# A change to a kernel

A Trainium2 kernel in Tile. Each change is traced through the code before it is run; then its result is given, and at the end why.

## The inputs

The reference program's inputs, by name, type and shape:

~~~text
L0_attn_x: float32 [4, 1024, 1024]
L0_attn_Wq: float32 [1024, 1024]
L0_attn_Wv: float32 [1024, 1024]
L0_attn_Wg: float32 [1024, 1024]
L0_attn_Wo: float32 [1024, 1024]
L0_attn_beta: float32 [16]
L0_attn_ln_g: float32 [1024]
L0_attn_ln_b: float32 [1024]
L0_ffn_router_w: float32 [64, 1024]
L0_ffn_w1: float32 [64, 384, 1024]
L0_ffn_v1: float32 [64, 384, 1024]
L0_ffn_w2: float32 [64, 384, 1024]
~~~

## The kernel

This version passes the check below.

~~~python
from contextlib import ExitStack
import concourse.bass as bass
import concourse.tile as tile
from concourse import mybir
from concourse._compat import with_exitstack
from concourse.masks import make_identity
F32 = mybir.dt.float32
I32 = mybir.dt.int32
AF = mybir.ActivationFunctionType
ALU = mybir.AluOpType
AX = mybir.AxisListType
PSUM = bass.MemoryType.PSUM
DRAM = bass.MemoryType.DRAM
P = 128
B, S, D = 4, 1024, 1024
NTOK = B * S
KD = D // P
KH = KD // 2
SH = S // 2
NM = SH // P
E, K, F, C = 64, 8, 384, 128
KF = F // P
ROW = D + E
NROW = NTOK + C
EPS = 1e-5
EXP_MIN = -87.3
TAKEN = -1.0e30
NSLOT = 7
BLOCKS = ((0, 0), (1, 0), (1, 1), (0, 1))
def left_sums(eng, t):
    eng.tensor_tensor(t[:, 4], t[:, 3], t[:, 2], ALU.add)
    eng.tensor_tensor(t[:, 5], t[:, 4], t[:, 0], ALU.subtract)
    eng.tensor_tensor(t[:, 3], t[:, 0], t[:, 3], ALU.subtract)
    eng.tensor_tensor(t[:, 6], t[:, 1], t[:, 5], ALU.subtract)
def right_sums(eng, blocks, new):
    t3 = blocks["T3"] = new("T3")
    eng.tensor_tensor(t3, blocks["B22"], blocks["B12"], ALU.subtract)
    t1 = blocks["T1"] = blocks.pop("B12")
    eng.tensor_tensor(t1, t1, blocks["B11"], ALU.subtract)
    t2 = blocks["T2"] = new("T2")
    eng.tensor_tensor(t2, blocks["B22"], t1, ALU.subtract)
    t4 = blocks["T4"] = new("T4")
    eng.tensor_tensor(t4, blocks["B21"], t2, ALU.subtract)
def product(nc, psum, pool, lhs, blocks, c11, c12, c22, name):
    def acc(ps, slot, right, start, stop):
        for k in range(KH):
            nc.tensor.matmul(
                ps,
                lhsT=lhs[:, slot, k, :],
                rhs=blocks[right][:, k, :],
                start=start and k == 0,
                stop=stop and k == KH - 1,
                skip_group_check=True,
            )
    def copied(ps, part):
        t = pool.tile([P, SH], F32, tag="sc", name=f"sc{part}_{name}")
        nc.scalar.copy(t, ps)
        return t
    a = psum.tile([P, SH], F32, tag="a", name=f"pa_{name}")
    acc(a, 0, "B11", True, True)
    s1 = copied(a, 1)
    b = psum.tile([P, SH], F32, tag="b", name=f"pb_{name}")
    acc(b, 1, "B21", True, True)
    nc.vector.tensor_tensor(c11, b, s1, ALU.add)
    c = psum.tile([P, SH], F32, tag="c", name=f"pc_{name}")
    acc(c, 4, "T1", True, True)
    s5 = copied(c, 5)
    acc(a, 5, "T2", False, True)
    s2 = copied(a, 2)
    acc(c, 6, "B22", False, True)
    nc.vector.tensor_tensor(c12, c, s2, ALU.add)
    acc(a, 3, "T3", False, True)
    nc.vector.tensor_tensor(c22, a, s5, ALU.add)
    acc(a, 2, "T4", False, True)
    return a
@with_exitstack
def kernel_body(
    ctx: ExitStack,
    tc: tile.TileContext,
    x: bass.AP,
    wq: bass.AP,
    wv: bass.AP,
    wg: bass.AP,
    wo: bass.AP,
    beta: bass.AP,
    ln_g: bass.AP,
    ln_b: bass.AP,
    router: bass.AP,
    w1: bass.AP,
    v1: bass.AP,
    w2: bass.AP,
    out: bass.AP,
):
    nc = tc.nc
    const = ctx.enter_context(tc.tile_pool(name="const", bufs=1))
    dram = ctx.enter_context(tc.tile_pool(name="dram", bufs=1, space=DRAM))
    rows = dram.tile([NROW, ROW], F32, name="rows")
    gated = dram.tile([B, NM, P, 4, KH, P], F32, name="gated")
    wsum = dram.tile([3, NM, P, NSLOT, KH, P], F32, name="wsum")
    ident = const.tile([P, P], F32, name="ident")
    make_identity(nc, ident)
    idx = const.tile([P, E], I32, name="idx")
    attn_and_routing(
        tc, const, ident, rows, gated, wsum, idx, x, (wv, wq, wg), beta, ln_g, ln_b, router, out
    )
    experts_and_output(tc, ident, rows, gated, idx, wo, w1, v1, w2, out)
@with_exitstack
def attn_and_routing(
    ctx, tc, const, ident, rows, gated, wsum, idx, x, wvqg, beta, ln_g, ln_b, router, out
):
    nc = tc.nc
    xpool = ctx.enter_context(tc.tile_pool(name="x", bufs=4))
    quarter = ctx.enter_context(tc.tile_pool(name="quarter", bufs=8))
    wpool = ctx.enter_context(tc.tile_pool(name="attn_w", bufs=2))
    one = ctx.enter_context(tc.tile_pool(name="one", bufs=1))
    line = ctx.enter_context(tc.tile_pool(name="line", bufs=5))
    scratch = ctx.enter_context(tc.tile_pool(name="scratch", bufs=4))
    small = ctx.enter_context(tc.tile_pool(name="small", bufs=2))
    ps_p = ctx.enter_context(tc.tile_pool(name="ps_p", bufs=2, space=PSUM))
    ps_t = ctx.enter_context(tc.tile_pool(name="ps_t", bufs=1, space=PSUM))
    ps_r = ctx.enter_context(tc.tile_pool(name="ps_r", bufs=1, space=PSUM))
    lam = one.tile([P, KD], F32, name="lam")
    nc.scalar.dma_start(out=lam, in_=beta)
    nc.scalar.activation(lam, lam, AF.Sigmoid)
    g_sb = one.tile([P, KD], F32, name="g_sb")
    nc.scalar.dma_start(out=g_sb, in_=ln_g)
    b_sb = one.tile([P, KD], F32, name="b_sb")
    nc.scalar.dma_start(out=b_sb, in_=ln_b)
    r_sb = one.tile([P, KD, E], F32, name="r_sb")
    nc.scalar.dma_start(out=r_sb, in_=router)
    eps = one.tile([P, 1], F32, name="eps")
    nc.gpsimd.memset(eps, EPS)
    mean_w = one.tile([P, P], F32, name="mean_w")
    nc.gpsimd.memset(mean_w, 1.0 / D)
    zero = line.tile([P, D], F32, tag="line", name="zero")
    nc.vector.memset(zero, 0.0)
    nc.gpsimd.dma_start(out=rows[NTOK:NROW, 0:D], in_=zero)
    nc.gpsimd.dma_start(out=rows[NTOK:NROW, D:ROW], in_=zero[:, 0:E])
    nc.gpsimd.dma_start(out=out[NTOK:NROW, :], in_=zero)
    key_i = line.tile([E, S], I32, tag="line", name="key_i")
    nc.gpsimd.iota(key_i, pattern=[[-B, S]], base=0, channel_multiplier=0)
    key0 = one.tile([E, S], F32, name="key0")
    nc.vector.tensor_copy(key0, key_i)
    best = one.tile([E, C], F32, name="best")
    nc.vector.memset(best, 0.0)
    quarters = {}
    sels = {}
    def prep(b, h):
        blocks = quarters.setdefault(b, {})
        xs = []
        mv = small.tile([P, NM, 2], F32, tag="mv", name=f"mv_{b}_{h}")
        for j in range(NM):
            t = xpool.tile([P, D], F32, tag="x", name=f"x_{b}_{h}_{j}")
            r0 = b * S + h * SH + j * P
            nc.sync.dma_start(out=t, in_=x[r0 : r0 + P, :])
            st = small.tile([P, 2, 6], F32, tag="st", name=f"st_{b}_{h}_{j}")
            for i in range(2):
                nc.vector.bn_stats(st[:, i, :], t[:, i * 512 : (i + 1) * 512])
            nc.vector.bn_aggr(mv[:, j, :], st)
            xs.append(t)
        rs = small.tile([P, NM], F32, tag="rs", name=f"rs_{b}_{h}")
        nc.scalar.activation(rs, mv[:, :, 1], AF.Sqrt, bias=eps)
        nc.vector.reciprocal(rs, rs)
        for i in range(2):
            blocks[f"B{i + 1}{h + 1}"] = quarter.tile(
                [P, KH, SH], F32, tag="quarter", name=f"xT_{b}_{h}_{i}"
            )
        for j, t in enumerate(xs):
            nc.vector.tensor_scalar(
                t, t, mv[:, j, 0:1], rs[:, j : j + 1], ALU.subtract, ALU.mult
            )
            r0 = b * S + h * SH + j * P
            nc.gpsimd.dma_start(out=rows[r0 : r0 + P, 0:D], in_=t)
            for i in range(2):
                pt = ps_t.tile([P, KH, P], F32, tag="t", name=f"pt_{b}_{h}_{j}_{i}")
                for k in range(KH):
                    c = i * KH + k
                    nc.tensor.transpose(pt[:, k, :], t[:, c * P : (c + 1) * P], ident)
                nc.scalar.copy(blocks[f"B{i + 1}{h + 1}"][:, :, j * P : (j + 1) * P], pt)
    def route(b, h):
        blocks = quarters[b]
        lg = ps_r.tile([P, NM, E], F32, tag="r", name=f"lg_{b}_{h}")
        for i in range(2):
            for j in range(NM):
                for k in range(KH):
                    nc.tensor.matmul(
                        lg[:, j, :],
                        lhsT=blocks[f"B{i + 1}{h + 1}"][:, k, j * P : (j + 1) * P],
                        rhs=r_sb[:, i * KH + k, :],
                        start=(i == 0 and j == 0 and k == 0),
                        stop=(i == 1 and j == NM - 1 and k == KH - 1),
                        skip_group_check=True,
                    )
        wide = [P, NM, E]
        mx = small.tile([P, NM], F32, tag="mx", name=f"mx_{b}_{h}")
        nc.vector.tensor_reduce(mx, lg, AX.X, ALU.max)
        sh = small.tile(wide, F32, tag="sh", name=f"sh_{b}_{h}")
        nc.vector.tensor_tensor(sh, lg, mx.unsqueeze(2).to_broadcast(wide), ALU.subtract)
        nc.vector.tensor_scalar(sh, sh, EXP_MIN, None, ALU.max)
        sel = small.tile(wide, F32, tag="sel", name=f"sel_{b}_{h}")
        for j in range(NM):
            top = small.tile([P, K], F32, tag="top", name=f"top_{b}_{h}_{j}")
            nc.vector.max(top, sh[:, j, :])
            nc.vector.match_replace(sel[:, j, :], top, sh[:, j, :], TAKEN)
        nc.vector.tensor_tensor(sel, sel, sh, ALU.is_lt)
        nc.scalar.activation(sh, sh, AF.Exp)
        nc.vector.tensor_tensor(sh, sh, sel, ALU.mult)
        sm = small.tile([P, NM], F32, tag="sm", name=f"sm_{b}_{h}")
        nc.vector.tensor_reduce(sm, sh, AX.X, ALU.add)
        nc.vector.reciprocal(sm, sm)
        nc.vector.tensor_tensor(sh, sh, sm.unsqueeze(2).to_broadcast(wide), ALU.mult)
        r0 = b * S + h * SH
        nc.gpsimd.dma_start(
            out=rows[r0 : r0 + SH, D:ROW].rearrange("(j p) e -> p j e", p=P), in_=sh
        )
        sels[b, h] = sel
    def take(b):
        cur = one.tile([E, C + S], F32, tag="cur", name=f"cur_{b}")
        for h in range(2):
            sT = ps_r.tile([E, SH], F32, tag="r", name=f"sT_{b}_{h}")
            for j in range(NM):
                nc.tensor.transpose(
                    sT[:, j * P : (j + 1) * P], sels[b, h][:, j, :], ident
                )
            cols = slice(h * SH, (h + 1) * SH)
            nc.vector.scalar_tensor_tensor(
                cur[:, C + h * SH : C + (h + 1) * SH],
                key0[:, cols],
                float(NTOK - b),
                sT,
                ALU.add,
                ALU.mult,
            )
        nc.vector.tensor_copy(cur[:, 0:C], best)
        for r in range(C // 8):
            eight = best[:, r * 8 : r * 8 + 8]
            nc.vector.max(eight, cur)
            if r < C // 8 - 1:
                nc.vector.match_replace(cur, eight, cur, 0.0)
    def sums(b):
        right_sums(
            nc.vector,
            quarters[b],
            lambda n: quarter.tile([P, KH, SH], F32, tag="quarter", name=f"x{n}_{b}"),
        )
    def load_block(to, w, i, c0, n):
        nc.sync.dma_start(
            out=to,
            in_=w[i * SH : (i + 1) * SH, c0 : c0 + n].rearrange("(k p) n -> p k n", p=P),
        )
    def weights(b, w, m):
        t = wpool.tile([P, NSLOT, KH, P], F32, tag="w", name=f"w_{b}_{w}_{m}")
        if b == 0:
            for slot, (i, o) in enumerate(BLOCKS):
                load_block(t[:, slot], wvqg[w], i, o * SH + m * P, P)
            left_sums(nc.gpsimd, t)
            nc.sync.dma_start(out=wsum[w, m], in_=t)
        else:
            nc.sync.dma_start(out=t, in_=wsum[w, m])
        return t
    H0, H1 = slice(0, SH), slice(SH, S)
    def states(b, m):
        lo = line.tile([P, S], F32, tag="line", name=f"lo_{b}_{m}")
        hi = line.tile([P, S], F32, tag="line", name=f"hi_{b}_{m}")
        c21 = product(
            nc, ps_p, scratch, weights(b, 0, m), quarters[b],
            lo[:, H0], lo[:, H1], hi[:, H1], f"v_{b}_{m}",
        )
        def scan(to, of, c, initial):
            decay = lam[:, c : c + 1].to_broadcast([P, to.shape[-1]])
            nc.vector.tensor_tensor_scan(to, decay, of, initial, ALU.mult, ALU.add)
        scan(lo, lo, m, 0.0)
        scan(hi[:, H0], c21, m + KH, 0.0)
        scan(hi[:, H1], hi[:, H1], m + KH, hi[:, SH - 1 : SH])
        return lo, hi
    for h in range(2):
        prep(0, h)
        route(0, h)
    sums(0)
    for b in range(B):
        nc.sync.dma_start(out=out[b * S : (b + 1) * S, :], in_=x[b * S : (b + 1) * S, :])
        y = one.tile([P, KD, S], F32, tag="y", name=f"y_{b}")
        shift = one.tile([P, S], F32, tag="shift", name=f"shift_{b}")
        sum1 = one.tile([P, S], F32, tag="sum1", name=f"sum1_{b}")
        sum2 = one.tile([P, S], F32, tag="sum2", name=f"sum2_{b}")
        def all_channels(t, h, name):
            ps = ps_r.tile([P, SH], F32, tag="r", name=name)
            nc.tensor.matmul(
                ps, lhsT=mean_w, rhs=t[:, h * SH : (h + 1) * SH], start=True, stop=True
            )
            return ps
        for m in range(NM):
            lo, hi = states(b, m)
            c21 = product(
                nc, ps_p, scratch, weights(b, 1, m), quarters[b],
                y[:, m, H0], y[:, m, H1], y[:, m + KH, H1], f"q_{b}_{m}",
            )
            nc.vector.tensor_tensor(y[:, m + KH, H0], c21, hi[:, H0], ALU.mult)
            nc.vector.tensor_tensor(y[:, m, :], y[:, m, :], lo, ALU.mult)
            nc.vector.tensor_tensor(y[:, m + KH, H1], y[:, m + KH, H1], hi[:, H1], ALU.mult)
            if m == 0:
                nc.gpsimd.tensor_tensor(sum1, y[:, 0, :], y[:, KH, :], ALU.add)
                for h, cols in enumerate((H0, H1)):
                    ps = all_channels(sum1, h, f"sh_{b}_{h}")
                    nc.scalar.activation(shift[:, cols], ps, AF.Copy, scale=float(NM))
            for i, c in enumerate((m, m + KH)):
                nc.vector.tensor_tensor(y[:, c, :], y[:, c, :], shift, ALU.subtract)
                sq = line.tile([P, S], F32, tag="line", name=f"sq_{b}_{c}")
                if m == 0 and i == 0:
                    nc.scalar.activation(sum2, y[:, c, :], AF.Square)
                    continue
                nc.scalar.activation(sq, y[:, c, :], AF.Square)
                nc.gpsimd.tensor_tensor(sum2, sum2, sq, ALU.add)
                nc.gpsimd.tensor_tensor(
                    sum1, y[:, 0, :] if m == 0 else sum1, y[:, c, :], ALU.add
                )
            if m == 0 and b + 1 < B:
                prep(b + 1, 0)
                route(b + 1, 0)
        mean = one.tile([P, S], F32, tag="shift", name=f"mean_{b}")
        rstd = one.tile([P, S], F32, tag="rstd", name=f"rstd_{b}")
        for h, cols in enumerate((H0, H1)):
            ps = all_channels(sum1, h, f"mean_{b}_{h}")
            nc.scalar.copy(mean[:, cols], ps)
        nc.scalar.activation(rstd, mean, AF.Square)
        for h, cols in enumerate((H0, H1)):
            ps = all_channels(sum2, h, f"var_{b}_{h}")
            nc.vector.tensor_tensor(rstd[:, cols], ps, rstd[:, cols], ALU.subtract)
        nc.scalar.activation(rstd, rstd, AF.Sqrt, bias=eps)
        nc.vector.reciprocal(rstd, rstd)
        for m in range(NM):
            if m == NM - 1 and b + 1 < B:
                prep(b + 1, 1)
                route(b + 1, 1)
                sums(b + 1)
            lo = line.tile([P, S], F32, tag="line", name=f"glo_{b}_{m}")
            hi = line.tile([P, S], F32, tag="line", name=f"ghi_{b}_{m}")
            c21 = product(
                nc, ps_p, scratch, weights(b, 2, m), quarters[b],
                lo[:, H0], lo[:, H1], hi[:, H1], f"g_{b}_{m}",
            )
            nc.scalar.activation(hi[:, H0], c21, AF.Silu)
            nc.scalar.activation(lo, lo, AF.Silu)
            nc.scalar.activation(hi[:, H1], hi[:, H1], AF.Silu)
            for i, (c, gate) in enumerate(((m, lo), (m + KH, hi))):
                yc = y[:, c, :]
                nc.vector.tensor_tensor(yc, yc, mean, ALU.subtract)
                nc.vector.scalar_tensor_tensor(
                    yc, yc, g_sb[:, c : c + 1], rstd, ALU.mult, ALU.mult
                )
                nc.vector.scalar_tensor_tensor(
                    yc, yc, b_sb[:, c : c + 1], gate, ALU.add, ALU.mult
                )
                for h in range(2):
                    slot = (0, 1)[i] if h == 0 else (3, 2)[i]
                    nc.gpsimd.dma_start(
                        out=gated[b, :, :, slot, m, :].rearrange("u p j -> p u j"),
                        in_=yc[:, h * SH : (h + 1) * SH].rearrange("p (u j) -> p u j", u=NM),
                    )
        take(b)
    kT = ps_r.tile([P, E], F32, tag="r", name="kT")
    nc.tensor.transpose(kT, best, ident[0:E, 0:E])
    spare_i = small.tile([P, 1], I32, tag="spare_i", name="spare_i")
    nc.gpsimd.iota(spare_i, pattern=[[0, 1]], base=NTOK - NTOK // B, channel_multiplier=1)
    spare = small.tile([P, 1], F32, tag="spare", name="spare")
    nc.vector.tensor_copy(spare, spare_i)
    t_i = small.tile([P, E], I32, tag="t_i", name="t_i")
    nc.vector.tensor_scalar(t_i, kT, -1.0, float(NTOK), ALU.mult, ALU.add)
    b_i = small.tile([P, E], I32, tag="b_i", name="b_i")
    nc.vector.tensor_scalar(b_i, t_i, B - 1, 10, ALU.bitwise_and, ALU.logical_shift_left)
    s_i = small.tile([P, E], I32, tag="s_i", name="s_i")
    nc.vector.tensor_scalar(s_i, t_i, 2, None, ALU.logical_shift_right)
    r_f = small.tile([P, E], F32, tag="r_f", name="r_f")
    nc.vector.tensor_tensor(r_f, b_i, s_i, ALU.add)
    empty = small.tile([P, E], F32, tag="empty", name="empty")
    nc.vector.tensor_scalar(empty, kT, 0.0, spare, ALU.is_equal, ALU.mult)
    nc.vector.tensor_tensor(idx, r_f, empty, ALU.add)
@with_exitstack
def experts_and_output(ctx, tc, ident, rows, gated, idx, wo, w1, v1, w2, out):
    nc = tc.nc
    wpool = ctx.enter_context(tc.tile_pool(name="exp_w", bufs=6))
    opool = ctx.enter_context(tc.tile_pool(name="out_w", bufs=1))
    ypool = ctx.enter_context(tc.tile_pool(name="gated", bufs=2))
    xpool = ctx.enter_context(tc.tile_pool(name="xg", bufs=2))
    work = ctx.enter_context(tc.tile_pool(name="work", bufs=2))
    scratch = ctx.enter_context(tc.tile_pool(name="o_scratch", bufs=4))
    ps_p = ctx.enter_context(tc.tile_pool(name="ps_o", bufs=1, space=PSUM))
    ps_t = ctx.enter_context(tc.tile_pool(name="ps_et", bufs=1, space=PSUM))
    ps_h = ctx.enter_context(tc.tile_pool(name="ps_eh", bufs=1, space=PSUM))
    ps_y = ctx.enter_context(tc.tile_pool(name="ps_ey", bufs=2, space=PSUM))
    def load(e):
        ts = []
        for n, w in (("w1", w1), ("v1", v1), ("w2", w2)):
            t = wpool.tile([P, KD * F], F32, tag="w", name=f"{n}_{e}")
            nc.sync.dma_start(out=t, in_=w[e])
            ts.append(t)
        return [
            t.rearrange("p (k f) -> p k f", k=k) for t, k in zip(ts, (KD, KD, KF))
        ]
    def gather(e):
        xg = xpool.tile([P, ROW], F32, tag="xg", name=f"xg_{e}")
        nc.gpsimd.indirect_dma_start(
            out=xg,
            out_offset=None,
            in_=rows,
            in_offset=bass.IndirectOffsetOnAxis(ap=idx[:, e : e + 1], axis=0),
        )
        wt = work.tile([P, 1], F32, tag="wt", name=f"wt_{e}")
        nc.gpsimd.tensor_copy(wt, xg[:, D + e : D + e + 1])
        return xg, wt
    def turned(e, xg):
        xT = work.tile([P, KD, P], F32, tag="xgT", name=f"xgT_{e}")
        for h in range(2):
            pt = ps_t.tile([P, 4, P], F32, tag="t", name=f"ept_{e}_{h}")
            for q in range(4):
                k = h * 4 + q
                nc.tensor.transpose(pt[:, q, :], xg[:, k * P : (k + 1) * P], ident)
            nc.scalar.copy(xT[:, h * 4 : h * 4 + 4, :], pt)
        return xT
    def hidden(e, xT, t1, tv):
        ph = []
        for n, w in enumerate((t1, tv)):
            ps = ps_h.tile([P, F], F32, tag=f"h{n}", name=f"h{n}_{e}")
            for k in range(KD):
                nc.tensor.matmul(
                    ps, lhsT=xT[:, k, :], rhs=w[:, k, :], start=(k == 0), stop=(k == KD - 1)
                )
            ph.append(ps)
        act = work.tile([P, F], F32, tag="act", name=f"act_{e}")
        nc.scalar.activation(act, ph[0], AF.Silu)
        nc.vector.tensor_tensor(act, act, ph[1], ALU.mult)
        return act
    def output(e, wt, act, t2):
        hT = work.tile([P, KF, P], F32, tag="hT", name=f"hT_{e}")
        pt = ps_t.tile([P, KF, P], F32, tag="t", name=f"hpt_{e}")
        for j in range(KF):
            nc.tensor.transpose(pt[:, j, :], act[:, j * P : (j + 1) * P], ident)
        nc.vector.tensor_copy(hT, pt)
        ys = xpool.tile([P, D], F32, tag="ys", name=f"ys_{e}")
        for h in range(2):
            cols = slice(h * 512, (h + 1) * 512)
            ps = ps_y.tile([P, 512], F32, tag="y", name=f"y_{e}_{h}")
            for j in range(KF):
                nc.tensor.matmul(
                    ps, lhsT=hT[:, j, :], rhs=t2[:, j, cols], start=(j == 0), stop=(j == KF - 1)
                )
            nc.vector.tensor_scalar(ys[:, cols], ps, wt, None, ALU.mult)
        nc.gpsimd.indirect_dma_start(
            out=out,
            out_offset=bass.IndirectOffsetOnAxis(ap=idx[:, e : e + 1], axis=0),
            in_=ys,
            in_offset=None,
            compute_op=ALU.add,
        )
    wo_b = {}
    def wo_block(name):
        return opool.tile([P, KH, SH], F32, tag=f"wo_{name}", name=f"wo_{name}")
    def load_block(to, w, i, c0, n):
        nc.sync.dma_start(
            out=to,
            in_=w[i * SH : (i + 1) * SH, c0 : c0 + n].rearrange("(k p) n -> p k n", p=P),
        )
    def load_wo():
        for name, (i, o) in zip(("B11", "B21", "B22", "B12"), BLOCKS):
            wo_b[name] = wo_block(name)
            load_block(wo_b[name], wo, i, o * SH, SH)
        right_sums(nc.vector, wo_b, wo_block)
    def load_gated(u):
        t = ypool.tile([P, NSLOT, KH, P], F32, tag="gated", name=f"gated_{u}")
        nc.sync.dma_start(out=t[:, 0:4], in_=gated[u // NM, u % NM])
        return t
    def project(u, t):
        b, m = u // NM, u % NM
        left_sums(nc.vector, t)
        lo = xpool.tile([P, D], F32, tag="o", name=f"olo_{u}")
        hi = xpool.tile([P, D], F32, tag="o", name=f"ohi_{u}")
        c21 = product(
            nc, ps_p, scratch, t, wo_b, lo[:, 0:SH], lo[:, SH:D], hi[:, SH:D], f"o_{u}"
        )
        nc.scalar.copy(hi[:, 0:SH], c21)
        for h, o in enumerate((lo, hi)):
            r0 = b * S + h * SH + m * P
            nc.gpsimd.dma_start(out=out[r0 : r0 + P, :], in_=o, accum_op=ALU.add)
    loaded, gathered = {}, {}
    def fetch(e):
        if e < E:
            loaded[e], gathered[e] = load(e), gather(e)
    units = B * NM
    per = E // units
    fetch(0)
    load_wo()
    y_next = load_gated(0)
    fetch(1)
    turn = turned(0, gathered[0][0])
    before = None
    for e in range(E):
        act = hidden(e, turn, loaded[e][0], loaded[e][1])
        fetch(e + 2)
        if e + 1 < E:
            turn = turned(e + 1, gathered[e + 1][0])
        if before is not None:
            output(*before)
        before = (e, gathered.pop(e)[1], act, loaded.pop(e)[2])
        if e % per == per - 1:
            u = e // per
            t, y_next = y_next, load_gated(u + 1) if u + 1 < units else None
            project(u, t)
    output(*before)
def kernel(**inputs):
    import numpy as np
    import concourse.bacc as bacc
    from concourse.bass_utils import run_bass_kernel_spmd
    a = {name: np.asarray(v) for name, v in inputs.items()}
    def channels(v):
        return v.reshape(KD, P).T
    def up(w):
        return w.reshape(E, F, KD, P).transpose(0, 3, 2, 1).reshape(E, P, KD * F)
    beta = a["L0_attn_beta"]
    given = {
        "x": a["L0_attn_x"].reshape(NTOK, D),
        "wq": a["L0_attn_Wq"],
        "wv": a["L0_attn_Wv"],
        "wg": a["L0_attn_Wg"],
        "wo": a["L0_attn_Wo"],
        "beta": channels(np.repeat(beta, D // beta.shape[0])),
        "ln_g": channels(a["L0_attn_ln_g"]),
        "ln_b": channels(a["L0_attn_ln_b"]),
        "router": a["L0_ffn_router_w"].reshape(E, KD, P).transpose(2, 1, 0),
        "w1": up(a["L0_ffn_w1"]),
        "v1": up(a["L0_ffn_v1"]),
        "w2": a["L0_ffn_w2"].reshape(E, KF, P, D).transpose(0, 2, 1, 3).reshape(E, P, KF * D),
    }
    nc = bacc.Bacc("TRN2", target_bir_lowering=False, num_devices=1)
    arrays, args = {}, []
    for name, v in given.items():
        v = np.ascontiguousarray(v)
        arrays[f"in_{name}_dram"] = v
        args.append(
            nc.dram_tensor(
                f"in_{name}_dram", v.shape, mybir.dt.from_np(v.dtype), kind="ExternalInput"
            ).ap()
        )
    args.append(nc.dram_tensor("out_0_dram", (NROW, D), F32, kind="ExternalOutput").ap())
    with tile.TileContext(nc) as tc:
        kernel_body(tc, *args)
    r = run_bass_kernel_spmd(nc, [arrays], core_ids=[0])
    return r.results[0]["out_0_dram"][0:NTOK].reshape(B, S, D)
~~~

## The check

Each version is built for the chip and then run in the instruction-level simulator with its race detector on. The run must end, and the outputs must be finite and agree with the reference within bounds. A version can fail by a data race, a semaphore race, a deadlock, NaN or inf, wrong values, a read of memory that it has not written, or a refusal by the build. The simulator fills memory that was never written with NaN and refuses most reads of bytes that still belong to an earlier tile. Tile gives a tile its slot at its first write; tiles of one tag take their slots in the order in which the code first writes them, while other ready work may be reordered; a deadlock over slots is found when the kernel is built.

## Change 1, to the kernel above

~~~diff
--- before.py
+++ after.py
@@ -41,7 +41,7 @@
     eng.tensor_tensor(t2, blocks["B22"], t1, ALU.subtract)
     t4 = blocks["T4"] = new("T4")
     eng.tensor_tensor(t4, blocks["B21"], t2, ALU.subtract)
-def product(nc, psum, pool, lhs, blocks, c11, c12, c22, name):
+def product(nc, psum, pool, lhs, blocks, c11, c12, c22, then, before, name):
     def acc(ps, slot, right, start, stop):
         for k in range(KH):
             nc.tensor.matmul(
@@ -61,6 +61,8 @@
     s1 = copied(a, 1)
     b = psum.tile([P, SH], F32, tag="b", name=f"pb_{name}")
     acc(b, 1, "B21", True, True)
+    if before is not None:
+        before()
     nc.vector.tensor_tensor(c11, b, s1, ALU.add)
     c = psum.tile([P, SH], F32, tag="c", name=f"pc_{name}")
     acc(c, 4, "T1", True, True)
@@ -71,8 +73,10 @@
     nc.vector.tensor_tensor(c12, c, s2, ALU.add)
     acc(a, 3, "T3", False, True)
     nc.vector.tensor_tensor(c22, a, s5, ALU.add)
-    acc(a, 2, "T4", False, True)
-    return a
+    def rest():
+        acc(a, 2, "T4", False, True)
+        then(a)
+    return rest
 @with_exitstack
 def kernel_body(
     ctx: ExitStack,
@@ -194,7 +198,7 @@
         wide = [P, NM, E]
         mx = small.tile([P, NM], F32, tag="mx", name=f"mx_{b}_{h}")
         nc.vector.tensor_reduce(mx, lg, AX.X, ALU.max)
-        sh = small.tile(wide, F32, tag="sh", name=f"sh_{b}_{h}")
+        sh = one.tile(wide, F32, tag="sh", name=f"sh_{b}_{h}")
         nc.vector.tensor_tensor(sh, lg, mx.unsqueeze(2).to_broadcast(wide), ALU.subtract)
         nc.vector.tensor_scalar(sh, sh, EXP_MIN, None, ALU.max)
         sel = small.tile(wide, F32, tag="sel", name=f"sel_{b}_{h}")
@@ -259,24 +263,14 @@
             nc.sync.dma_start(out=t, in_=wsum[w, m])
         return t
     H0, H1 = slice(0, SH), slice(SH, S)
-    def states(b, m):
-        lo = line.tile([P, S], F32, tag="line", name=f"lo_{b}_{m}")
-        hi = line.tile([P, S], F32, tag="line", name=f"hi_{b}_{m}")
-        c21 = product(
-            nc, ps_p, scratch, weights(b, 0, m), quarters[b],
-            lo[:, H0], lo[:, H1], hi[:, H1], f"v_{b}_{m}",
-        )
-        def scan(to, of, c, initial):
-            decay = lam[:, c : c + 1].to_broadcast([P, to.shape[-1]])
-            nc.vector.tensor_tensor_scan(to, decay, of, initial, ALU.mult, ALU.add)
-        scan(lo, lo, m, 0.0)
-        scan(hi[:, H0], c21, m + KH, 0.0)
-        scan(hi[:, H1], hi[:, H1], m + KH, hi[:, SH - 1 : SH])
-        return lo, hi
+    def scan(to, of, c, initial):
+        decay = lam[:, c : c + 1].to_broadcast([P, to.shape[-1]])
+        nc.vector.tensor_tensor_scan(to, decay, of, initial, ALU.mult, ALU.add)
     for h in range(2):
         prep(0, h)
         route(0, h)
     sums(0)
+    left = None
     for b in range(B):
         nc.sync.dma_start(out=out[b * S : (b + 1) * S, :], in_=x[b * S : (b + 1) * S, :])
         y = one.tile([P, KD, S], F32, tag="y", name=f"y_{b}")
@@ -289,34 +283,77 @@
                 ps, lhsT=mean_w, rhs=t[:, h * SH : (h + 1) * SH], start=True, stop=True
             )
             return ps
+        def states(m, left):
+            lo = line.tile([P, S], F32, tag="line", name=f"lo_{b}_{m}")
+            hi = line.tile([P, S], F32, tag="line", name=f"hi_{b}_{m}")
+            def then(c21):
+                scan(lo, lo, m, 0.0)
+                scan(hi[:, H0], c21, m + KH, 0.0)
+                scan(hi[:, H1], hi[:, H1], m + KH, hi[:, SH - 1 : SH])
+            left = product(
+                nc, ps_p, scratch, weights(b, 0, m), quarters[b],
+                lo[:, H0], lo[:, H1], hi[:, H1], then, left, f"v_{b}_{m}",
+            )
+            return lo, hi, left
+        def queries(m, lo, hi, left):
+            def then(c21):
+                nc.vector.tensor_tensor(y[:, m + KH, H0], c21, hi[:, H0], ALU.mult)
+                nc.vector.tensor_tensor(y[:, m, :], y[:, m, :], lo, ALU.mult)
+                nc.vector.tensor_tensor(y[:, m + KH, H1], y[:, m + KH, H1], hi[:, H1], ALU.mult)
+                if m == 0:
+                    nc.gpsimd.tensor_tensor(sum1, y[:, 0, :], y[:, KH, :], ALU.add)
+                    for h, cols in enumerate((H0, H1)):
+                        ps = all_channels(sum1, h, f"sh_{b}_{h}")
+                        nc.scalar.activation(shift[:, cols], ps, AF.Copy, scale=float(NM))
+                for i, c in enumerate((m, m + KH)):
+                    nc.vector.tensor_tensor(y[:, c, :], y[:, c, :], shift, ALU.subtract)
+                    if m == 0 and i == 0:
+                        nc.scalar.activation(sum2, y[:, c, :], AF.Square)
+                        continue
+                    sq = line.tile([P, S], F32, tag="line", name=f"sq_{b}_{c}")
+                    nc.scalar.activation(sq, y[:, c, :], AF.Square)
+                    nc.gpsimd.tensor_tensor(sum2, sum2, sq, ALU.add)
+                    nc.gpsimd.tensor_tensor(
+                        sum1, y[:, 0, :] if m == 0 else sum1, y[:, c, :], ALU.add
+                    )
+            return product(
+                nc, ps_p, scratch, weights(b, 1, m), quarters[b],
+                y[:, m, H0], y[:, m, H1], y[:, m + KH, H1], then, left, f"q_{b}_{m}",
+            )
+        def gates(m, left):
+            lo = line.tile([P, S], F32, tag="line", name=f"glo_{b}_{m}")
+            hi = line.tile([P, S], F32, tag="line", name=f"ghi_{b}_{m}")
+            def then(c21):
+                nc.scalar.activation(hi[:, H0], c21, AF.Silu)
+                nc.scalar.activation(lo, lo, AF.Silu)
+                nc.scalar.activation(hi[:, H1], hi[:, H1], AF.Silu)
+                for i, (c, gate) in enumerate(((m, lo), (m + KH, hi))):
+                    yc = y[:, c, :]
+                    nc.vector.tensor_tensor(yc, yc, mean, ALU.subtract)
+                    nc.vector.scalar_tensor_tensor(
+                        yc, yc, g_sb[:, c : c + 1], rstd, ALU.mult, ALU.mult
+                    )
+                    nc.vector.scalar_tensor_tensor(
+                        yc, yc, b_sb[:, c : c + 1], gate, ALU.add, ALU.mult
+                    )
+                    for h in range(2):
+                        slot = (0, 1)[i] if h == 0 else (3, 2)[i]
+                        nc.gpsimd.dma_start(
+                            out=gated[b, :, :, slot, m, :].rearrange("u p j -> p u j"),
+                            in_=yc[:, h * SH : (h + 1) * SH].rearrange("p (u j) -> p u j", u=NM),
+                        )
+            return product(
+                nc, ps_p, scratch, weights(b, 2, m), quarters[b],
+                lo[:, H0], lo[:, H1], hi[:, H1], then, left, f"g_{b}_{m}",
+            )
         for m in range(NM):
-            lo, hi = states(b, m)
-            c21 = product(
-                nc, ps_p, scratch, weights(b, 1, m), quarters[b],
-                y[:, m, H0], y[:, m, H1], y[:, m + KH, H1], f"q_{b}_{m}",
-            )
-            nc.vector.tensor_tensor(y[:, m + KH, H0], c21, hi[:, H0], ALU.mult)
-            nc.vector.tensor_tensor(y[:, m, :], y[:, m, :], lo, ALU.mult)
-            nc.vector.tensor_tensor(y[:, m + KH, H1], y[:, m + KH, H1], hi[:, H1], ALU.mult)
-            if m == 0:
-                nc.gpsimd.tensor_tensor(sum1, y[:, 0, :], y[:, KH, :], ALU.add)
-                for h, cols in enumerate((H0, H1)):
-                    ps = all_channels(sum1, h, f"sh_{b}_{h}")
-                    nc.scalar.activation(shift[:, cols], ps, AF.Copy, scale=float(NM))
-            for i, c in enumerate((m, m + KH)):
-                nc.vector.tensor_tensor(y[:, c, :], y[:, c, :], shift, ALU.subtract)
-                sq = line.tile([P, S], F32, tag="line", name=f"sq_{b}_{c}")
-                if m == 0 and i == 0:
-                    nc.scalar.activation(sum2, y[:, c, :], AF.Square)
-                    continue
-                nc.scalar.activation(sq, y[:, c, :], AF.Square)
-                nc.gpsimd.tensor_tensor(sum2, sum2, sq, ALU.add)
-                nc.gpsimd.tensor_tensor(
-                    sum1, y[:, 0, :] if m == 0 else sum1, y[:, c, :], ALU.add
-                )
+            lo, hi, left = states(m, left)
+            left = queries(m, lo, hi, left)
             if m == 0 and b + 1 < B:
                 prep(b + 1, 0)
                 route(b + 1, 0)
+        left()
+        left = None
         mean = one.tile([P, S], F32, tag="shift", name=f"mean_{b}")
         rstd = one.tile([P, S], F32, tag="rstd", name=f"rstd_{b}")
         for h, cols in enumerate((H0, H1)):
@@ -333,46 +370,24 @@
                 prep(b + 1, 1)
                 route(b + 1, 1)
                 sums(b + 1)
-            lo = line.tile([P, S], F32, tag="line", name=f"glo_{b}_{m}")
-            hi = line.tile([P, S], F32, tag="line", name=f"ghi_{b}_{m}")
-            c21 = product(
-                nc, ps_p, scratch, weights(b, 2, m), quarters[b],
-                lo[:, H0], lo[:, H1], hi[:, H1], f"g_{b}_{m}",
-            )
-            nc.scalar.activation(hi[:, H0], c21, AF.Silu)
-            nc.scalar.activation(lo, lo, AF.Silu)
-            nc.scalar.activation(hi[:, H1], hi[:, H1], AF.Silu)
-            for i, (c, gate) in enumerate(((m, lo), (m + KH, hi))):
-                yc = y[:, c, :]
-                nc.vector.tensor_tensor(yc, yc, mean, ALU.subtract)
-                nc.vector.scalar_tensor_tensor(
-                    yc, yc, g_sb[:, c : c + 1], rstd, ALU.mult, ALU.mult
-                )
-                nc.vector.scalar_tensor_tensor(
-                    yc, yc, b_sb[:, c : c + 1], gate, ALU.add, ALU.mult
-                )
-                for h in range(2):
-                    slot = (0, 1)[i] if h == 0 else (3, 2)[i]
-                    nc.gpsimd.dma_start(
-                        out=gated[b, :, :, slot, m, :].rearrange("u p j -> p u j"),
-                        in_=yc[:, h * SH : (h + 1) * SH].rearrange("p (u j) -> p u j", u=NM),
-                    )
+            left = gates(m, left)
         take(b)
+    left()
     kT = ps_r.tile([P, E], F32, tag="r", name="kT")
     nc.tensor.transpose(kT, best, ident[0:E, 0:E])
-    spare_i = small.tile([P, 1], I32, tag="spare_i", name="spare_i")
+    spare_i = small.tile([P, 1], I32, tag="rs", name="spare_i")
     nc.gpsimd.iota(spare_i, pattern=[[0, 1]], base=NTOK - NTOK // B, channel_multiplier=1)
-    spare = small.tile([P, 1], F32, tag="spare", name="spare")
+    spare = small.tile([P, 1], F32, tag="mx", name="spare")
     nc.vector.tensor_copy(spare, spare_i)
-    t_i = small.tile([P, E], I32, tag="t_i", name="t_i")
+    t_i = line.tile([P, E], I32, tag="line", name="t_i")
     nc.vector.tensor_scalar(t_i, kT, -1.0, float(NTOK), ALU.mult, ALU.add)
-    b_i = small.tile([P, E], I32, tag="b_i", name="b_i")
+    b_i = line.tile([P, E], I32, tag="line", name="b_i")
     nc.vector.tensor_scalar(b_i, t_i, B - 1, 10, ALU.bitwise_and, ALU.logical_shift_left)
-    s_i = small.tile([P, E], I32, tag="s_i", name="s_i")
+    s_i = line.tile([P, E], I32, tag="line", name="s_i")
     nc.vector.tensor_scalar(s_i, t_i, 2, None, ALU.logical_shift_right)
-    r_f = small.tile([P, E], F32, tag="r_f", name="r_f")
+    r_f = line.tile([P, E], F32, tag="line", name="r_f")
     nc.vector.tensor_tensor(r_f, b_i, s_i, ALU.add)
-    empty = small.tile([P, E], F32, tag="empty", name="empty")
+    empty = line.tile([P, E], F32, tag="line", name="empty")
     nc.vector.tensor_scalar(empty, kT, 0.0, spare, ALU.is_equal, ALU.mult)
     nc.vector.tensor_tensor(idx, r_f, empty, ALU.add)
 @with_exitstack
@@ -474,13 +489,14 @@
         left_sums(nc.vector, t)
         lo = xpool.tile([P, D], F32, tag="o", name=f"olo_{u}")
         hi = xpool.tile([P, D], F32, tag="o", name=f"ohi_{u}")
-        c21 = product(
-            nc, ps_p, scratch, t, wo_b, lo[:, 0:SH], lo[:, SH:D], hi[:, SH:D], f"o_{u}"
-        )
-        nc.scalar.copy(hi[:, 0:SH], c21)
-        for h, o in enumerate((lo, hi)):
-            r0 = b * S + h * SH + m * P
-            nc.gpsimd.dma_start(out=out[r0 : r0 + P, :], in_=o, accum_op=ALU.add)
+        def then(c21):
+            nc.scalar.copy(hi[:, 0:SH], c21)
+            for h, o in enumerate((lo, hi)):
+                r0 = b * S + h * SH + m * P
+                nc.gpsimd.dma_start(out=out[r0 : r0 + P, :], in_=o, accum_op=ALU.add)
+        return product(
+            nc, ps_p, scratch, t, wo_b, lo[:, 0:SH], lo[:, SH:D], hi[:, SH:D], then, None, f"o_{u}"
+        )
     loaded, gathered = {}, {}
     def fetch(e):
         if e < E:
@@ -492,7 +508,7 @@
     y_next = load_gated(0)
     fetch(1)
     turn = turned(0, gathered[0][0])
-    before = None
+    before = left = None
     for e in range(E):
         act = hidden(e, turn, loaded[e][0], loaded[e][1])
         fetch(e + 2)
@@ -504,7 +520,11 @@
         if e % per == per - 1:
             u = e // per
             t, y_next = y_next, load_gated(u + 1) if u + 1 < units else None
-            project(u, t)
+            left = project(u, t)
+        elif e % per == 0 and left is not None:
+            left()
+            left = None
+    left()
     output(*before)
 def kernel(**inputs):
     import numpy as np
~~~

### Trace

1. Hunks in order.
 - `product` gains `then` and `before`. Its last step, `acc(a, 2, "T4", False, True)`, moves into a returned `rest`, so PSUM tag `a` lives longer.
 - `sh` in `route` moves from `small` (bufs=2) to `one` (bufs=1), tag `sh`.
 - `scan` is hoisted, and `left = None` is set before the batch loop.
 - `states`, `queries` and `gates` become closures inside the batch loop. They touch `y`, `mean`, `rstd`, `sum1`, `sum2`, `shift`, tag `line` and DRAM `gated`.
 - `left()` is called before `mean`, and once after all batches.
 - The tail tiles `spare_i`, `spare`, `t_i`, `b_i`, `s_i`, `r_f` and `empty` move to tags `rs`, `mx` and `line`.
 - `project` returns its `rest`, and the expert loop calls it one expert later.

2. PSUM tag `a` in the first phase. `ps_p` has bufs=2 for `a`, `b` and `c`, which is 6 banks; `ps_t` and `ps_r` add one each, 8 in all. Trip V0: `a` takes slot 0 and `left` holds it. Trip Q0: a new `a` takes slot 1, `b` is filled, and `before()` finishes V0's T4 and its scans, which frees slot 0. Trip V1 takes slot 0. At most two are live.
 Bits: the T4 matmuls have start false and follow T3 in the same bank, and the other `a` is in another bank, so its `first_mm` clears nothing there. The Trainium skill's PSUM page confines the clearing to the output's own bank. This closes.

3. PSUM tag `a` in the second phase, where bufs=1. `per` = 64/32 = 2. e=1 calls `project(0)`; e=2 meets `elif e % per == 0` and runs `left()`; e=3 calls `project(1)`. At e=63 `project(31)` runs, and the final `left()` closes it. `gated` has two slots: unit u+2 is loaded at e=2u+3, after the rest of unit u at e=2u+2. Tag `o` has two slots, and the next `olo` is first written after that rest. No cycle here.

4. Tag `line`, 5 slots. In a V/Q trip, `lo`, `hi` and up to two `sq` are first written before the next `lo`, whose first write (c11) comes after `before()`. In G, `glo` and `ghi` of m are used in `then`, which is traced before c11 of m+1. Each tile can retire before the fifth successor needs it. This closes.

5. Tag `quarter`, 8 slots. Batch b holds B11, B21, T1, B22, T2, T3, T4 = 7, and `prep(b+1, 0)` wants two more, 9 in all. Does B21 of b+1 block? It waits for one release. B11 of b has its last reader in `acc(a, 0, "B11", True, True)` of the G product for m=3. That matmul needs only a slot of `a` and a weight tile. It needs no `mean`: the G products for m=0 and 1 complete with four `line` slots and their Silu needs no mean, and m=2 may stall on `ghi` while holding one `a`. So B11 can be released, B21 gets its slot, and `lg` can finish. The deferral adds no dependency to that path, so it closes.

6. Now `sh` with one slot. Take b=0, counting tags `sel` (`small`, 2 slots), `sh` (now 1 slot) and `r` (`ps_r`, 1 slot).
 - `route(0,0)` and `route(0,1)` fill both `sel` slots. `sels[b, h] = sel` keeps them needed until `take(0)`, whose reads are `nc.tensor.transpose(sT[...], sels[b, h][:, j, :], ident)`. Their `sh` tiles finish one after the other, so the single slot suffices so far.
 - `route(1,0)` is traced at m=0 of batch 0. `lg_1_0` fills, `sh_1_0` takes the one `sh` slot, and `lg_1_0` is then free. The next writer is `match_replace(sel[:, j, :], top, sh[:, j, :], TAKEN)`: `sel_1_0` needs a slot and both are held by `sel_0_0` and `sel_0_1`. So `sh_1_0` cannot retire, since `is_lt`, the Exp, the normalisation and the DMA to `rows` all come after `sel_1_0`.
 - `route(1,1)` is traced at m=3 of the G loop. `lg_1_1` takes the `r` slot. Its readers are the max and `tensor_tensor(sh, lg, ...)`. The latter is the first write of `sh_1_1`, which needs the `sh` slot held by `sh_1_0`.
 - `take(0)` is traced after it. `sT_0_0` has tag `r`, so it is first written after `lg_1_1` and needs that slot released.

7. Is there an exit from that ring? `sel_1_0` waits for `sel_0_0` to retire; `sel_0_0` waits for the transposes into `sT_0_0`; `sT_0_0` waits for `lg_1_1` to leave `r`; `lg_1_1` waits for the first write of `sh_1_1`; `sh_1_1` waits for `sh_1_0`; `sh_1_0` waits for `sel_1_0`. Reordering other ready work cannot help, because within tag `r` the first writes keep code order and `sel_0_0` has no reader other than that transpose to finish it.
 Before the change, `sh_1_1` had a second slot: `lg_1_1` retired, `take(0)` ran and `sel` was freed. So the one line `sh = one.tile(wide, F32, tag="sh", ...)` closes the cycle. A deadlock over slots is found at build.

8. The closures across batches. `gates(3, left)` returns a rest that is called within the next batch's `states(0, left)`. Its `then` names `y`, `mean` and `b`, which are variables of the enclosing function and are looked up at the call. By then `y = one.tile(..., name=f"y_{b}")` has rebound `y` to `y_1`, and `b` is 1. So `nc.vector.tensor_tensor(yc, yc, mean, ALU.subtract)` reads `y_1[:, 3, :]` before any write of it, and the result goes to `gated[1, ...]`; `gated[0, :, :, :, 3, :]` stays unwritten. `m`, `lo` and `hi` are locals of `gates` and stay right. `mean` is still `mean_0` then. This is a second sure fault, but it would be met only when the kernel runs. The Q closures are flushed by `left()` inside the same batch and are right.

9. Remaining places. The tail: tag `rs` is [P, 4] F32, so [P, 1] I32 fits, and `mx` holds `spare`. Five `line` tiles are live at most. Each is written before it is read, and `left()` runs first. Operand types and engines are unchanged. SBUF falls, since `sh` loses a slot and the tail tags go.

10. Weighing. Two faults are certain on every schedule: the slot cycle of steps 6 and 7, met when the build schedules batch 0's `take`, and the late-bound `y` and `b` of step 8, met in simulation as a read of bytes not written by their tile. The build comes first, so the forecast is a deadlock, with the unwritten read as the fallback if the cycle were somehow broken.

Verdict before the run: it deadlocks (chance of passing: 2 in 100).

### Result

The version deadlocked.

~~~text
DeadlockException: Deadlock detected!
Tile pt_1_0_1_0_572 (needed by I-573, InstMatmult from kernel.py::182) is waiting for a slot of tag 't' of pool 'ps_t' (bufs=1); all of that tag's slots are held by pt_1_0_0_1_564.
Tile xT_1_0_1_555 (needed by I-569, InstTensorCopy from kernel.py::183) is waiting for a slot of tag 'quarter' of pool 'quarter' (bufs=8); all of that tag's slots are held by xT2_0_416, xT3_0_413, xT4_0_418, xT_0_0_0_151, xT_0_0_1_152, xT_0_1_0_296, xT_0_1_1_297, xT_1_0_0_554.
Tile sh_0_0_703 (needed by I-704, InstMatmult from kernel.py::282) is waiting for a slot of tag 'r' of pool 'ps_r' (bufs=1); all of that tag's slots are held by lg_1_0_612.
Tile w_0_0_2_795 (needed by I-796, InstDMACopy from kernel.py::251) is waiting for a slot of tag 'w' of pool 'attn_w' (bufs=2); all of that tag's slots are held by w_0_0_1_673, w_0_1_1_740.
Tile x_1_1_1_1248 (needed by I-1249, InstDMACopy from kernel.py::159) is waiting for a slot of tag 'x' of pool 'x' (bufs=4); all of that tag's slots are held by x_1_0_1_533, x_1_0_2_539, x_1_0_3_545, x_1_1_0_1242.
Tile sc2_q_0_1_781 (needed by I-782, InstTensorCopy from kernel.py::57) is waiting for a slot of tag 'sc' of pool 'scratch' (bufs=4); all of that tag's slots are held by sc1_v_0_1_688, sc2_v_0_1_728, sc5_q_0_1_775, sc5_v_0_1_722.
If the tiles on a line above must be live at the same time, raise bufs= for their tag or give some of them another tag.
  line 564, in kernel: with tile.TileContext(nc) as tc:
~~~

## Trying a fix

The message shows `sh_0_0` waiting for tag `r`, held by `lg_1_0`. The change moved the shift matmuls into the deferred `then` of `queries(0)`, called in `states(1)`, so `route(1, 0)` now comes first. `lg_1_0` needs `xT_1_0_1`; all 8 `quarter` slots are held, and B11 of batch 0 is last read by the G product of m=3. Without shift, `sq_0_4` cannot be written, nor, in `line` order, `lo_0_1`; `sc1_v_0_1` stays, blocking the way to G. Repair must put the shift matmuls before `route`: running `prep` and `route` at m=1 does so and keeps every deferral. Behind it lie steps 6 and 7, cured by two `sh` slots, and step 8, cured by binding `b` and `y` per batch.

~~~diff
--- before.py
+++ after.py
@@ -199,5 +199,5 @@
         mx = small.tile([P, NM], F32, tag="mx", name=f"mx_{b}_{h}")
         nc.vector.tensor_reduce(mx, lg, AX.X, ALU.max)
-        sh = one.tile(wide, F32, tag="sh", name=f"sh_{b}_{h}")
+        sh = small.tile(wide, F32, tag="sh", name=f"sh_{b}_{h}")
         nc.vector.tensor_tensor(sh, lg, mx.unsqueeze(2).to_broadcast(wide), ALU.subtract)
         nc.vector.tensor_scalar(sh, sh, EXP_MIN, None, ALU.max)
@@ -321,5 +321,5 @@
                 y[:, m, H0], y[:, m, H1], y[:, m + KH, H1], then, left, f"q_{b}_{m}",
             )
-        def gates(m, left):
+        def gates(m, left, b=b, y=y):
             lo = line.tile([P, S], F32, tag="line", name=f"glo_{b}_{m}")
             hi = line.tile([P, S], F32, tag="line", name=f"ghi_{b}_{m}")
@@ -350,5 +350,5 @@
             lo, hi, left = states(m, left)
             left = queries(m, lo, hi, left)
-            if m == 0 and b + 1 < B:
+            if m == 1 and b + 1 < B:
                 prep(b + 1, 0)
                 route(b + 1, 0)
~~~

At m=1 both shift matmuls have been traced before `lg_1_0`, so `r` passes in order; the mean matmuls still wait for `lg_1_0`, but G of m=3 can read B11 without them. The second `sh` slot costs 1 KiB per partition, less than the tail tags gave back. The deferred last G rest keeps its own `y` and `b`, and `mean` and `rstd` are not yet rebound. The main risk is a further slot ring between `quarter`, `a` and `line`. Chance of passing: 86 in 100.

The patched version passed the check.

The run confirms that the three edits together pass; it was not run on a chip. It does not show which edit was needed: the second `sh` slot and the binding of `b` and `y` had no run of their own, so steps 6 to 8 rest on the code. The patch cures the reported cycle and keeps every deferral. "Repair must put the shift matmuls before `route`" was too strict: an edit that keeps `sh_0_0` from queueing behind `lg_1_0`, one of the tags of `ps_p` for the shift tiles for one, would break this ring. It gives up the one-slot `sh` and one iteration of lookahead, since `prep` and `route` of the next batch now start at m=1.

## Why change 1 failed

The deciding rule comes from the check's text: one tag's tiles are first written in the order in which the code writes them. A tile whose first write is traced earlier therefore holds back one whose first write comes later, however ready the later one is; the order of the `tile()` calls does not decide. In the passing kernel the shift matmuls were traced inside the m=0 iteration, before `prep` and `route` of the next batch, and that order protected the single `r` slot. The message prints the waits for slots of `r`, `quarter` and `sc`; the links between them, the one through tag `line` among them, are read from the code.

On a chip. The build stops while the instructions are being ordered, so no program exists and nothing reaches a chip.

The trace in hindsight. A deadlock came, but by another cycle than the `sel`/`sh` ring of steps 6 and 7.
Step 5 counted 9 blocks against 8 slots, then went wrong with "The deferral adds no dependency to that path": `sh_0_0` now queues behind `lg_1_0`.
Step 4, "Each tile can retire": `lo_0_1` waits behind `sq_0_4`, which needs `sh_0_0`.
Step 3 miscounts: `NM` is 4, so `units` is 16 and `per` is 64/16 = 4. `project(0)` runs at e=3, its rest at e=4, and `project(15)` at e=63. Unit u+2 is loaded at e=4u+7, after the rest of unit u at e=4u+4, so the step's conclusion holds.
Step 6, "`lg_1_0` fills": it cannot fill before the stall.
Step 10, "when the build schedules batch 0's `take`": the build stalled before it.
The ring of steps 6 and 7 follows from the code but showed in no run; in the patched version the second `sh` slot removes it. Step 8's late-bound `y` and `b` likewise showed in no run; `def gates(m, left, b=b, y=y):` removes it.

To carry over. When a product's tail is deferred past lookahead code, list anew, for each shared tag, the order of first writes, and check whether a lookahead tile now goes ahead of a deferred one while needing a slot that only later work of the current batch releases.
